# Start-up loads split over two queues, the first image's low half moved between engines, and the closing sequence of the vector engine reordered

A Trainium2 kernel in raw Bass, reviewed for correctness before it was run.

## The reference

~~~python
import numpy as np
import jax
import jax.numpy as jnp
def _softmax(x, axis=-1):
    return jax.nn.softmax(x, axis=axis)
def _gelu(x):
    return jax.nn.gelu(x, approximate=True)
def _silu(x):
    return jax.nn.silu(x)
def _sigmoid(x):
    return jax.nn.sigmoid(x)
def _layernorm(x, axis=-1, eps=1e-05):
    m = jnp.mean(x, axis=axis, keepdims=True)
    v = jnp.var(x, axis=axis, keepdims=True)
    return (x - m) / jnp.sqrt(v + eps)
def _scatter_add(tgt, idx, src, axis=0):
    return tgt.at[idx].add(src)
def _segment_sum(src, seg, n):
    return jax.ops.segment_sum(src, seg, n)
kernel_name = 'mk_conv_seq_d1_conv_nhwc256_r2_3cfb64'
def setup_inputs(seed: int=0):
    np.random.seed(seed)
    _w = jnp.asarray
    def _rec_inputs():
        import jax
        import jax.numpy as jnp
        _gk = jax.random.key(seed)
        x = -0.0003929 + 0.9999 * jax.random.normal(jax.random.fold_in(_gk, 1), (16, 32, 32, 128), jnp.float32)
        return x
    x = _rec_inputs()
    def _L0_conv_setup():
        import math
        import jax, jax.numpy as jnp
        import numpy as np
        B, H, W, C = (16, 32, 32, 128)
        _POS = [(-1, -1), (-1, 0), (-1, 1), (0, -1), (0, 0), (0, 1), (1, -1), (1, 0), (1, 1)]
        def _local_attn(hn, w_qkv, b_qkv):
            Bb, Hh, Ww, Cc = hn.shape
            qkv = jnp.einsum('bhwc,dc->bhwd', hn, w_qkv) + b_qkv
            q, k, v = jnp.split(qkv, 3, axis=-1)
            kp = jnp.pad(k, ((0, 0), (1, 1), (1, 1), (0, 0)))
            vp = jnp.pad(v, ((0, 0), (1, 1), (1, 1), (0, 0)))
            scale = 1.0 / math.sqrt(Cc)
            scores = jnp.stack([(q * kp[:, 1 + dy:1 + dy + Hh, 1 + dx:1 + dx + Ww, :]).sum(-1) for dy, dx in _POS], axis=-1) * scale
            w = jax.nn.softmax(scores, axis=-1)
            out = jnp.zeros_like(v)
            for i, (dy, dx) in enumerate(_POS):
                out = out + w[..., i:i + 1] * vp[:, 1 + dy:1 + dy + Hh, 1 + dx:1 + dx + Ww, :]
            return out
        key = jax.random.key(seed)
        ks = jax.random.split(key, 6)
        return {'h': jax.random.normal(ks[0], (B, H, W, C), jnp.float32), 'w_perc': jax.random.normal(ks[1], (3 * C, 1, 3, 3), jnp.float32) * 0.1, 'b_perc': jnp.zeros((3 * C,), jnp.float32), 'w_up1': jax.random.normal(ks[2], (2 * C, 3 * C, 1, 1), jnp.float32) * 0.02, 'b_up1': jnp.zeros((2 * C,), jnp.float32), 'w_up2': jax.random.normal(ks[3], (C, 2 * C, 1, 1), jnp.float32) * 0.02, 'b_up2': jnp.zeros((C,), jnp.float32), 'w_qkv': jax.random.normal(ks[4], (3 * C, C), jnp.float32) * 0.02, 'b_qkv': jnp.zeros((3 * C,), jnp.float32)}
    _L0_conv_all = _L0_conv_setup()
    _L0_conv_in = {k: v for k, v in _L0_conv_all.items() if k in ('w_perc', 'b_perc', 'w_up1', 'b_up1', 'w_up2', 'b_up2', 'w_qkv', 'b_qkv')}
    del _L0_conv_all
    return {'x': x, 'L0_conv_w_perc': _L0_conv_in['w_perc'], 'L0_conv_b_perc': _L0_conv_in['b_perc'], 'L0_conv_w_up1': _L0_conv_in['w_up1'], 'L0_conv_b_up1': _L0_conv_in['b_up1'], 'L0_conv_w_up2': _L0_conv_in['w_up2'], 'L0_conv_b_up2': _L0_conv_in['b_up2'], 'L0_conv_w_qkv': _L0_conv_in['w_qkv'], 'L0_conv_b_qkv': _L0_conv_in['b_qkv']}
def reference(x, L0_conv_w_perc, L0_conv_b_perc, L0_conv_w_up1, L0_conv_b_up1, L0_conv_w_up2, L0_conv_b_up2, L0_conv_w_qkv, L0_conv_b_qkv):
    import jax
    import jax.numpy as jnp
    def _L0_conv_ref(h, w_perc, b_perc, w_up1, b_up1, w_up2, b_up2, w_qkv, b_qkv):
        import math
        import jax, jax.numpy as jnp
        import numpy as np
        B, H, W, C = (16, 32, 32, 128)
        _POS = [(-1, -1), (-1, 0), (-1, 1), (0, -1), (0, 0), (0, 1), (1, -1), (1, 0), (1, 1)]
        def _local_attn(hn, w_qkv, b_qkv):
            Bb, Hh, Ww, Cc = hn.shape
            qkv = jnp.einsum('bhwc,dc->bhwd', hn, w_qkv) + b_qkv
            q, k, v = jnp.split(qkv, 3, axis=-1)
            kp = jnp.pad(k, ((0, 0), (1, 1), (1, 1), (0, 0)))
            vp = jnp.pad(v, ((0, 0), (1, 1), (1, 1), (0, 0)))
            scale = 1.0 / math.sqrt(Cc)
            scores = jnp.stack([(q * kp[:, 1 + dy:1 + dy + Hh, 1 + dx:1 + dx + Ww, :]).sum(-1) for dy, dx in _POS], axis=-1) * scale
            w = jax.nn.softmax(scores, axis=-1)
            out = jnp.zeros_like(v)
            for i, (dy, dx) in enumerate(_POS):
                out = out + w[..., i:i + 1] * vp[:, 1 + dy:1 + dy + Hh, 1 + dx:1 + dx + Ww, :]
            return out
        Cc = h.shape[-1]
        x = jnp.transpose(h, (0, 3, 1, 2))
        perceived = jax.lax.conv_general_dilated(x, w_perc, window_strides=(1, 1), padding='SAME', feature_group_count=Cc, dimension_numbers=('NCHW', 'OIHW', 'NCHW')) + b_perc[None, :, None, None]
        hid = jnp.einsum('bphw,dp->bdhw', perceived, w_up1[:, :, 0, 0]) + b_up1[None, :, None, None]
        hid = jax.nn.gelu(hid, approximate=False)
        dx = jnp.einsum('bdhw,cd->bchw', hid, w_up2[:, :, 0, 0]) + b_up2[None, :, None, None]
        x_new = x + dx
        h_new = jnp.transpose(x_new, (0, 2, 3, 1))
        h_attn = _local_attn(h_new, w_qkv, b_qkv)
        return h_new + h_attn
    def _gn(v, G=32, eps=1e-05):
        B_, H_, W_, C_ = v.shape
        g = v.reshape(B_, H_, W_, G, C_ // G)
        m = jnp.mean(g, axis=(1, 2, 4), keepdims=True)
        s = jnp.var(g, axis=(1, 2, 4), keepdims=True)
        return ((g - m) / jnp.sqrt(s + eps)).reshape(v.shape)
    def _ln_c(v, eps=1e-06):
        m = jnp.mean(v, axis=-1, keepdims=True)
        s = jnp.var(v, axis=-1, keepdims=True)
        return (v - m) / jnp.sqrt(s + eps)
    def _ln_t(v, eps=1e-05):
        m = jnp.mean(v, axis=-1, keepdims=True)
        s = jnp.var(v, axis=-1, keepdims=True)
        return (v - m) / jnp.sqrt(s + eps)
    def _to_tokens(v):
        B_, H_, W_, C_ = v.shape
        return v.reshape(B_, H_ * W_, C_)
    def _from_tokens(t, like):
        return t.reshape(like.shape)
    x = _L0_conv_ref(x, L0_conv_w_perc, L0_conv_b_perc, L0_conv_w_up1, L0_conv_b_up1, L0_conv_w_up2, L0_conv_b_up2, L0_conv_w_qkv, L0_conv_b_qkv)
    return x
_drawn_inputs = setup_inputs
def setup_inputs(seed=0):
    import zlib
    import numpy as np
    out = dict(_drawn_inputs(seed))
    spreads = {'L0_conv_b_perc': (0.0, 0.8),
     'L0_conv_b_up1': (0.0, 0.524),
     'L0_conv_b_up2': (0.0, 0.1),
     'L0_conv_b_qkv': (0.0, 0.1)}
    factors = {'L0_conv_w_perc': 3.011, 'L0_conv_w_up1': 2.804}
    for name, (base, spread) in spreads.items():
        noise = np.random.default_rng([zlib.crc32(name.encode()), seed]).standard_normal(out[name].shape)
        drawn = base * np.exp(spread * noise) if base else spread * noise
        out[name] = jnp.asarray(drawn.astype(out[name].dtype))
    for name, factor in factors.items():
        out[name] = (out[name] * factor).astype(out[name].dtype)
    return out
~~~

## The kernel before

This version passed the check below.

Parts that the change does not touch are left out, as marked.

~~~python
from contextlib import ExitStack
import numpy as np
import concourse.bass as bass
from concourse import mybir
from concourse.alu_op_type import AluOpType as ALU
ACT = mybir.ActivationFunctionType
AX = mybir.AxisListType
F32 = mybir.dt.float32
F32R = mybir.dt.float32r
BF16 = mybir.dt.bfloat16
P = 128
B, H, W, C = 16, 32, 32, 128
PIX = H * W
TR = P // W
T = H // TR
CH = 512
NCH = PIX // CH
HID = 2 * C
WINDOW = P + 2 * W
NZ = 5
NEAR = 3 * W
KEYS = NEAR + NZ
STEP = P
VT = C + 1
NEG = -1e30
SCALE = float(C) ** -0.5
K4 = 4
WIN = W // K4
S = H * WIN
NJ = 6
ROWW = WIN + 2
PLANE = H * ROWW
M_PLACE = {1: (0, 0), 3: (0, S), 2: (1, 0), 4: (1, S), 0: (2, 0), 5: (2, S)}
M_ORDER = (1, 3, 2, 4, 0, 5)
T_PLACE = {j: i for i, j in enumerate(M_ORDER)}
T_PARTS = (slice(0, 4), slice(4, 6))
def place(col):
    return col % K4 * WIN + col // K4
def window_masks(dtype):
# ... lines 40 to 59 left out
def build(nc, x_planes, x_rows, w_perc, b_perc, w1_c, b_up1, w2_c, b_up2, wqk_c, wv_c, b_qkv, ident_bf_c,
          mask_c, zero_c, out):
    with ExitStack() as ctx:
        def sb(name, shape, dt=F32):
            return ctx.enter_context(nc.sbuf_tensor(name, shape, dt))
        def sem(name):
            return ctx.enter_context(nc.semaphore(name))
        def psum(name, banks):
            return ctx.enter_context(nc.psum_tensor(name, [P, banks, CH], F32))
# ... lines 69 to 129 left out
        def o_of(i):
            return o_rows.get(i, o_sb) if isinstance(i, int) else o_sb
        def h_of(i, par):
            return h_last[:, :] if isinstance(i, int) and i == B - 1 else h_around[:, par, :]
        def v_of(i, par):
            return v_last[:, :, :] if isinstance(i, int) and i == B - 1 else v_sb[:, par, :, :]
        def by_row(a):
            return a.rearrange("p (d o) -> p d o", d=3)
        v_flat = v_sb[:, 0, :, :].rearrange("p t c -> p (t c)")
        y_flat = y[:, :, :, :].rearrange("p h k s -> p (h k s)")
        hid_flat = hid[:, :, :].rearrange("p h c -> p (h c)")
        m_flat, s_flat, work_flat = (a[:, :, :].rearrange("p b c -> p (b c)") for a in (m_ps, s_ps, work))
        tap0, sum02, mix02 = (by_row(a[:, 0:3 * HID]) for a in (q_sb, v_flat, o_sb))
        acc = [m_ps[:, :, 0:HID], by_row(work_flat[:, 0:3 * HID]), by_row(s_flat[:, 0:3 * HID])]
        diag = y_flat[:, 0:9 * P].rearrange("p (m d c) -> p m d c", m=3, d=3)
        end0 = by_row(ptc[:, :, :].rearrange("p t k -> p (t k)"))
        weff = {1: by_row(m_flat[:, 0:3 * HID]), 3: by_row(m_flat[:, 3 * HID:6 * HID]),
                2: by_row(hid_flat[:, 0:3 * HID]), 4: acc[1]}
        TAPS = (0, 2)
        first_in = sem("first_in")
        filters_in = sem("filters_in")
        ident_in = sem("ident_in")
        biases_in = sem("biases_in")
        weights_in = sem("weights_in")
        x_loaded = [sem(f"x_loaded{i}") for i in range(2)]
        xr_loaded = [sem(f"xr_loaded{i}") for i in range(2)]
        stored = [sem(f"stored{i}") for i in range(2)]
        zeroed = sem("zeroed")
        wt_ready = sem("wt_ready")
# ... lines 159 to 192 left out
        ru_done = sem("ru_done")
        y_part_done = sem("y_part_done")
        y_done = sem("y_done")
        h_done = sem("h_done")
# ... lines 197 to 201 left out
        pt_done = sem("pt_done")
        pt_moved = sem("pt_moved")
        pt_dve_done = sem("pt_dve_done")
        pt_pool_done = sem("pt_pool_done")
        o_done = sem("o_done")
        fcge_done = sem("fcge_done")
        tp_done = sem("tp_done")
        tlo_done = sem("tlo_done")
        hlo_done = sem("hlo_done")
        h_hi_done = sem("h_hi_done")
        h_lo_done = sem("h_lo_done")
        w2hi_done = sem("w2hi_done")
        wa_hi_done = sem("wa_hi_done")
        wa_lo_done = sem("wa_lo_done")
        w2lo_done = sem("w2lo_done")
        pn_done = sem("pn_done")
        V_PARTS = (range(0, 3), range(3, 6), range(6, 8))
        Z_PARTS = (((0, 0, 3), (1, 0, 1)), ((1, 1, 3), (2, 0, 2)))
        N_W = 7
        PLACED = TR * 3
        MOVED = PLACED * 16
        LATE = ((B - 3, 0), (B - 3, 1), (B - 2, 0), (B - 2, 1), (B - 1, 0))
        def p_blocks(row, tiles=range(T)):
            for dk in range(3):
                shift, near = divmod(row + dk - 1, TR)
                first, end = max(tiles[0], -shift), min(tiles[-1] + 1, T - shift)
                yield (slice(row * W, (row + 1) * W), slice(first, end), slice(dk * W, (dk + 1) * W),
                       slice(near * W, (near + 1) * W), slice(first + shift, end + shift),
                       slice((near + 2 - dk) * W, (near + 3 - dk) * W))
# ... lines 231 to 256 left out
        def s_bank(g):
            return s_ps[:, g, :].rearrange("p (t k) -> p t k", k=STEP)
        def is_image(n, i):
            return isinstance(n, int) and n == i
        def m_bank(n, half, b):
            if is_image(n, 0):
                return ((m_ps[:, 0, :], m_ps[:, 1, :], s_ps[:, 0, :]),
                        (work[:, 2, :], m_ps[:, 2, :], s_ps[:, 1, :]))[half][b]
            return m_ps[:, b, :]
        def m_count(n, half, b):
            return 2 * b + half + 1 if is_image(n, 0) else n * 6 + (3 * half + b + 1)
        def from_image(n, base):
            return not isinstance(n, int) or n >= base
        block = ctx.enter_context(nc.Block())
        @block.sync
        def _(sp):
            def load(dst, src, **kw):
                sp.dma_start(dst, src, **kw).then_inc(weights_in, 16)
            def load_planes(n, par):
                sp.dma_start(xp[:, par, :, :, :].rearrange("p k r w -> p (k r w)"), x_planes[n]).then_inc(
                    x_loaded[par], 16)
            def load_rows(n, par):
                sp.dma_start(xr[:, par, :], x_rows[n]).then_inc(xr_loaded[par], 16)
            sp.dma_start(w1T[:, :, :].rearrange("p m d -> p (m d)"), w1_c).then_inc(first_in, 16)
            load_planes(0, 0)
            load(w2T[:, :], w2_c)
            load(wqk_in[:, :, :].rearrange("p j c -> p (j c)"), wqk_c)
            load(wv_in[:, :], wv_c)
            load(bqk[:, :], b_qkv[0:2 * C].rearrange("(j p) -> p j", p=P), allow_slow_non_contiguous=True)
            load(bv[:, :], b_qkv[2 * C:3 * C].partition_broadcast(P))
            sp.dma_start(bp[:, :], b_perc.rearrange("(c m) -> c m", m=3)).then_inc(biases_in, 16)
            sp.dma_start(b1[:, :], b_up1.rearrange("(h p) -> p h", p=P),
                         allow_slow_non_contiguous=True).then_inc(biases_in, 16)
            sp.dma_start(b2[:, :], b_up2.rearrange("(p a) -> p a", a=1)).then_inc(biases_in, 16)
            load(mask_bf[:, :, :], mask_c)
            load(zeros[:, :, :], zero_c)
            load_planes(1, 1)
            load_rows(0, 0)
            load_rows(1, 1)
            def store_out(n):
                for g in range(2):
                    sp.wait_ge(o_done, n * 2 - 5 + g)
                    sp.dma_start(out[n - 3][:, g * CH:(g + 1) * CH],
                                 o_sb[:, g * CH:(g + 1) * CH]).then_inc(stored[g], 16)
            def store_late():
                for i, (n, g) in enumerate(LATE):
                    sp.wait_ge(o_done, (B - 3) * 2 + i + 1)
                    sp.dma_start(out[n][:, g * CH:(g + 1) * CH],
                                 o_of(n)[:, g * CH:(g + 1) * CH]).then_inc(stored[g], 16)
                for a in range(2):
                    cols = slice(CH + a * CH // 2, CH + (a + 1) * CH // 2)
                    sp.wait_ge(o_done, B * 2 + a)
                    sp.dma_start(out[B - 1][:, cols], o_of(B - 1)[:, cols]).then_inc(stored[1], 16)
            def move_p(n, par):
                if isinstance(n, int) and n == 2:
                    sp.wait_ge(zeroed, 5)
                sp.wait_ge(ptc_done, n * 2 - 2)
                for row in range(TR):
                    for rows, there, cols, to_rows, to_there, to_cols in p_blocks(row):
                        sp.dma_start(pt[to_rows, par, to_there, to_cols], ptc[rows, there, cols]).then_inc(pt_moved, 16)
            def body(n, par, conv, attn, store, more):
                if conv and (not isinstance(n, int) or n + 2 < B):
                    sp.wait_ge(ab_done, n * 2 + 2)
                    sp.wait_ge(fcge_done, n * 3 + 3)
                    load_planes(n + 2, par)
                if store:
                    move_p(n, par)
                if attn and (not isinstance(n, int) or n + 1 < B):
                    sp.wait_ge(h_done, n * 2)
                    load_rows(n + 1, 1 - par)
                if store and from_image(n, 3):
                    store_out(n)
            steady(sp, body, store_late)
            for g in range(2):
                sp.wait_ge(stored[g], 16 * (B + g))
        @block.tensor
        def _(pe):
            def keep_busy(count):
                for _ in range(count):
                    pe.matmul(work[:, 2, HID + 8:CH], w1T[:, 0, 0:P], w1T[:, 0, 8:HID], start=True, stop=True)
            def middle_tap():
                pe.wait_ge(first_in, 16)
                keep_busy(5)
                for dy in range(3):
                    pe.wait_ge(diag_done, 3 * dy + 3)
                    for m in range(3):
                        last = pe.matmul(acc[1][:, dy, :], diag[:, m, dy, :], w1T[:, m, :], start=(m == 0),
                                         stop=(m == 2))
                last.then_inc(tap1_done, 1)
            def small_weights():
                pe.wait_ge(weights_in, 16 * N_W)
                wq, wk = wqk_in[:, 0, :], wqk_in[:, 1, :]
# ... lines 349 to 352 left out
                for g in range(2):
                    for m in range(3):
                        last = pe.matmul(work[:, 2, g:g + 1], w1T[:, m, g * P:(g + 1) * P], bp[:, m:m + 1],
                                         start=(m == 0), stop=(m == 2))
                last.then_inc(b1_ready, 1)
# ... lines 358 to 374 left out
            def unit(n, par, i):
# ... lines 376 to 378 left out
                if half == 0 and i in (0, 4):
                    pe.wait_ge(thi_done, n * 2 + (1 if i == 0 else 2))
                    pe.wait_ge(tlo_done, n * 2 + (1 if i == 0 else 2))
                if col == 0 and half == 0 and is_image(n, 1):
                    pe.wait_ge((m13_done, ru_done, ru_done)[b], (1, 1, 2)[b])
# ... lines 384 to 412 left out
            def up(n):
                def add(c, w, half, h, **kw):
                    return pe.matmul(up_bank(n, c), w[:, half * C:(half + 1) * C], h[:, half, c * CH:(c + 1) * CH], **kw)
                pe.wait_ge(hhi_done, n * 2 - 1)
                pe.wait_ge(hlo_done, n * 2 - 1)
                if from_image(n, 2):
                    pe.wait_ge(z_done, n * 4 - 4)
                if is_image(n, 2):
                    pe.wait_ge(v_done, 3)
                for c in range(NCH):
                    add(c, w2hi, 0, hid_hi, start=True, stop=False)
                    add(c, w2lo, 0, hid_hi, start=False, stop=False)
                    add(c, w2hi, 0, hid_lo, start=False, stop=False)
                pe.wait_ge(hhi_done, n * 2)
                for c in range(NCH):
                    add(c, w2hi, 1, hid_hi, start=False, stop=False)
                    add(c, w2lo, 1, hid_hi, start=False, stop=False)
                pe.wait_ge(hlo_done, n * 2)
                for c in range(NCH):
                    add(c, w2hi, 1, hid_lo, start=False, stop=True).then_inc(up_ready, 1)
            def project_q(n, hp, c, b):
                cols = slice(W + c * CH, W + (c + 1) * CH)
                pe.matmul(work[:, b, :], wqk[:, :], h_of(n - 1, hp)[:, cols], start=True, stop=True).then_inc(q_ready, 1)
            def project_q_parts(n, c):
                if from_image(n, 2):
                    pe.wait_ge(rmax_done, n * 8 + (4 * c - 12))
                if from_image(n, 3):
                    pe.wait_ge(o_done, n * 2 + (c - 5))
                cols = slice(c * CH, (c + 1) * CH)
# ... lines 442 to 519 left out
            def body(n, par, conv, attn, store, more):
# ... lines 521 to 548 left out
                if attn:
# ... lines 550 to 554 left out
                    for g in range(2):
                        pe.wait_ge(q_done, n * 2 + (g - 1))
                        score(n, 1 - par, g)
                if not is_image(n, 1):
                    units(9, 10, 11)
            steady(pe, body, last_attention)
        @block.scalar
        def _(act):
            act.dma_start(wp[:, :, :, :], w_perc.rearrange("(c m) a y x -> c m (a y) x", m=3)).then_inc(filters_in, 16)
            act.dma_start(ident_bf[:, :], ident_bf_c).then_inc(ident_in, 16)
            def high_t(n, par):
                act.wait_ge(td_done, n * 4 + 4)
                act.wait_ge(tp_done, n * 2 + 2)
                for part in T_PARTS:
                    nc.scalar.copy(thi[:, par, part, :], t[:, part, :]).then_inc(thi_done, 1)
            def take_m13(n, half):
                act.wait_ge(m_ready, m_count(n, half, 0))
                if half or from_image(n, 1):
                    act.wait_ge(ru_done, n * 2 + half)
                nc.scalar.copy(m13[:, :], m_bank(n, half, 0)).then_inc(m13_done, 1)
            def gelu(n, half):
                act.wait_ge(y_part_done, n * 8 + (4 * half + 4))
                act.wait_ge(y_done, n * 2 + (half + 1))
                if isinstance(n, int) and n == 0:
                    act.wait_ge(b1_done, 1)
                if from_image(n, 1):
                    act.wait_ge(hlo_done, n * 2 + (half - 1))
                nc.scalar.activation(hid[:, half, :].rearrange("p (r k s) -> p k r s", k=K4, s=WIN),
                                     y[:, half, :, :].rearrange("p k (r s) -> p k r s", s=WIN), ACT.Gelu,
                                     bias=b1eff[:, half:half + 1]).then_inc(hid_done, 1)
            def high_hid(n, half):
                act.wait_ge(hid_done, n * 2 + (half + 1))
                if from_image(n, 1):
                    act.wait_ge(up_ready, n * 2)
                nc.scalar.copy(hid_hi[:, half, :], hid[:, half, :]).then_inc(hhi_done, 1)
            def first_products(i):
                for dy in range(3):
                    nc.scalar.activation(acc[i][:, dy, :], w1T[:, 0, :], ACT.Copy,
                                         scale=wg[:, 0, dy, i:i + 1]).then_inc(first_done, 1)
            def prime_gelu():
                nc.scalar.activation(primer[:, :], w1T[:, 0, 0:1], ACT.Gelu).then_inc(primed, 1)
            def prime_exp():
                act.wait_ge(primed, B + 1)
                nc.scalar.activation(primer[:, :], w1T[:, 0, 0:1], ACT.Exp).then_inc(primed, 1)
            act.wait_ge(zeroed, 1)
            nc.scalar.activation(primer[:, :], h_around[:, 0, 0:1], ACT.Gelu).then_inc(primed, 1)
            act.wait_ge(first_in, 16)
            act.wait_ge(filters_done, 1)
            for i in TAPS:
                first_products(i)
            act.wait_ge(ident_in, 16)
            for dy in range(3):
                for m in range(3):
                    nc.scalar.activation(diag[:, m, dy, :], ident_bf[:, :], ACT.Copy,
                                         scale=wg[:, m, dy, 1:2]).then_inc(diag_done, 1)
            act.wait_ge(acc_done, 6)
# ... lines 611 to 630 left out
            nc.scalar.copy(w2hi[:, :], w2T[:, :]).then_inc(w2hi_done, 1)
            def place(hp, row, tiles=range(T)):
                for rows, there, cols, to_rows, to_there, to_cols in p_blocks(row, tiles):
                    nc.scalar.copy(pt[to_rows, hp, to_there, to_cols], ptc[rows, there, cols]).then_inc(pt_done, 1)
# ... lines 635 to 654 left out
            def last_gelu():
                half, rows = H // 2, S // 2
                for c in range(NCH):
                    act.wait_ge(y_part_done, B * 8)
                    act.wait_ge(y_done, B * 2 + c)
                    if c == 0:
                        act.wait_ge(hlo_done, B * 2 - 2)
                    nc.scalar.activation(hid[:, 1, c * CH:(c + 1) * CH].rearrange("p (r k s) -> p k r s", k=K4, s=WIN),
                                         y[:, 1, :, c * rows:(c + 1) * rows].rearrange("p k (r s) -> p k r s", s=WIN),
# ... lines 664 to 759 left out
                        exp(n, i)
                if conv:
                    prime_gelu()
            steady(act, body, last)
        @block.vector
        def _(dve):
            dve.wait_ge(filters_in, 16)
            nc.vector.tensor_scalar(wg[:, :, :, :], wp[:, :, :, :], -1 / 6, None, ALU.mult).then_inc(filters_done, 1)
            dve.wait_ge(filters_done, 1)
            dve.wait_ge(first_in, 16)
            def rows(a):
                return a.rearrange("p (r w) -> p r w", w=WIN)
            def transform_ab(n, par):
                d1, d2, d3, d4 = (xp[:, par, k, :, 1:WIN + 1] for k in range(K4))
                dve.wait_ge(x_loaded[par], n * 8 + (8 if par else 16))
                if from_image(n, 1):
                    dve.wait_ge(tlo_done, n * 2)
                nc.vector.scalar_tensor_tensor(out=rows(ab[:, 0, :]), in0=d2, scalar=-4.0, in1=d4, op0=ALU.mult,
                                               op1=ALU.add).then_inc(ab_done, 1)
# ... lines 779 to 786 left out
            def low_t(n, par):
                for i, part in enumerate(T_PARTS):
                    dve.wait_ge(thi_done, n * 2 + (i + 1))
                    nc.vector.tensor_tensor(tlo[:, par, part, :], t[:, part, :], thi[:, par, part, :].bitcast(F32),
                                            ALU.subtract).then_inc(tlo_done, 1)
            def low_h(n, hp):
                for c in range(NCH):
                    cols = slice(c * CH, (c + 1) * CH)
                    dve.wait_ge(h_hi_done, n * 2 + (c - 1))
                    if from_image(n, 2):
                        dve.wait_ge(q_ready, n * 2 - 2)
                    nc.vector.tensor_tensor(h_lo[:, cols], h_of(n - 1, hp)[:, W + c * CH:W + (c + 1) * CH],
                                            h_hi[:, cols].bitcast(F32), ALU.subtract).then_inc(h_lo_done, 1)
            def low_weights(j, k):
                dve.wait_ge(whi_done, k)
                nc.vector.tensor_tensor(wlo[:, j, :, :], weff[j], whi[:, j, :, :].bitcast(F32),
                                        ALU.subtract).then_inc(wlo_dve_done, 1)
            def low_end(j, tap, by, k):
                dve.wait_ge(whi_done, k)
                nc.vector.scalar_tensor_tensor(out=wlo[:, j, :, :], in0=tap, scalar=by,
                                               in1=whi[:, j, :, :].bitcast(F32), op0=ALU.mult,
                                               op1=ALU.subtract).then_inc(wlo_dve_done, 1)
            for k, i in enumerate(TAPS):
                for m in (1, 2):
                    for dy in range(3):
                        if m == 1:
                            dve.wait_ge(first_done, dy + 1 if k == 0 else 6)
                        else:
                            dve.wait_ge(acc_done, 6 * k + dy + 1)
                        to = tap0 if i == 0 and m == 2 else acc[i]
                        nc.vector.scalar_tensor_tensor(out=to[:, dy, :], in0=w1T[:, m, :],
                                                       scalar=wg[:, m, dy, i:i + 1], in1=acc[i][:, dy, :],
                                                       op0=ALU.mult, op1=ALU.add).then_inc(acc_done, 1)
                        if k == 1 and m == 2 and dy == 0:
                            transform_ab(0, 0)
            transform(0, 0)
# ... lines 823 to 840 left out
            nc.vector.scalar_tensor_tensor(out=weff[3], in0=acc[1], scalar=-0.5, in1=mix02, op0=ALU.mult,
                                           op1=ALU.subtract).then_inc(weff_done, 1)
            nc.vector.tensor_tensor(weff[2], sum02, acc[1], ALU.subtract).then_inc(weff_done, 1)
            low_weights(3, 4)
            dve.wait_ge(weff_done, 3)
            nc.vector.scalar_tensor_tensor(out=weff[4], in0=acc[1], scalar=0.5, in1=mix02, op0=ALU.mult,
                                           op1=ALU.subtract).then_inc(weff_done, 1)
            low_weights(2, 5)
            low_weights(4, 6)
# ... lines 850 to 852 left out
            def combine(n, half):
# ... lines 854 to 856 left out
                if half or from_image(n, 1):
                    dve.wait_ge(y_part_done, n * 8 + 4 * half)
                nc.vector.tensor_tensor(ps_sb[:, :], m13[:, :], m_bank(n, half, 1), ALU.add).then_inc(ps_done, 1)
                nc.vector.tensor_tensor(ru_sb[:, :], m13[:, :], m_bank(n, half, 1), ALU.subtract).then_inc(ru_done, 1)
            def combine_y(n, half):
                i = half + 1
# ... lines 863 to 865 left out
                dve.wait_ge(ps_done, n * 2 + i)
                nc.vector.tensor_tensor(y[:, half, 0, :], p, s, ALU.add).then_inc(y_part_done, 1)
                nc.vector.scalar_tensor_tensor(out=y[:, half, 2, :], in0=s, scalar=4.0, in1=p, op0=ALU.mult,
                                               op1=ALU.add).then_inc(y_part_done, 1)
                dve.wait_ge(ru_done, n * 2 + i)
                nc.vector.scalar_tensor_tensor(out=y[:, half, 3, :], in0=u, scalar=8.0, in1=r, op0=ALU.mult,
                                               op1=ALU.add).then_inc(y_part_done, 1)
                nc.vector.scalar_tensor_tensor(out=y[:, half, 1, :], in0=u, scalar=2.0, in1=r, op0=ALU.mult,
                                               op1=ALU.add).then_inc(y_part_done, 1)
            def finish_y(n, half):
                dve.wait_ge(m_ready, m_count(n, half, 2))
                dve.wait_ge(y_part_done, n * 8 + (4 * half + 3))
                y03 = y[:, half, 0:4:3, :]
                nc.vector.tensor_tensor(y03, y03, m_bank(n, half, 2).rearrange("p (k s) -> p k s", k=2),
# ... lines 880 to 918 left out
            def turn_p(n, g):
# ... lines 920 to 926 left out
                nc.vector.transpose(ptc[:, tiles, :], p_sb[:, tiles, 0:NEAR]).then_inc(ptc_done, 1)
            def add_h(n, hp, g):
                cols = slice(g * CH, (g + 1) * CH)
                dve.wait_ge(o_ready, n * 2 + (g - 5))
                if from_image(n, 4) and not (isinstance(n, int) and n > B):
                    dve.wait_ge(stored[g], n * 16 - 48)
                nc.vector.tensor_tensor(o_of(n - 3)[:, cols], o_bank(n, g), h_of(n - 3, hp)[:, W + g * CH:W + (g + 1) * CH],
                                        ALU.add).then_inc(o_done, 1)
            def place(hp, row, tiles=range(T)):
                for rows, there, cols, to_rows, to_there, to_cols in p_blocks(row, tiles):
                    nc.vector.tensor_copy(pt[to_rows, hp, to_there, to_cols],
                                          ptc[rows, there, cols]).then_inc(pt_dve_done, 1)
            def finish_last_y():
                dve.wait_ge(m_ready, B * 6)
                dve.wait_ge(y_part_done, B * 8 - 1)
                sums = m_ps[:, 2, :].rearrange("p (k s) -> p k s", k=2)
                for c in range(NCH):
# ... lines 944 to 946 left out
            def last():
# ... lines 948 to 952 left out
                dve.wait_ge(o_ready, n * 2 - 6)
                place(0, 3)
                take_v(n, hp, 0)
                place(0, 2)
                add_zero_keys(n, 0, (0,))
                last_row_max(0, 1, (0, 1, 2))
# ... lines 959 to 962 left out
                last_row_max(1, 3, (0, 1))
                sums(n, 0)
                add_zero_keys(n, 1, (1,))
                last_row_max(1, 4, (2, 3))
                take_v(n, hp, 2)
                turn_p(n, 0)
                sums(n, 1)
                dve.wait_ge(ptc_done, n * 2 - 1)
                dve.wait_ge(o_ready, n * 2 - 4)
                for row in (2, 3):
                    place(1, row, range(0, 4))
                turn_p(n, 1)
                add_h(n, 1, 1)
                dve.wait_ge(ptc_done, n * 2)
                place(1, 2, range(4, 8))
                add_both_h()
                add_h(n + 2, 1, 0)
                add_last_h()
            def add_both_h():
                n = B + 1
                dve.wait_ge(o_ready, n * 2 - 4)
                nc.vector.tensor_tensor(o_of(n - 3).rearrange("p (g c) -> p g c", g=2), m_ps[:, 1:3, :],
                                        h_of(n - 3, 0)[:, W:W + PIX].rearrange("p (g c) -> p g c", g=2),
                                        ALU.add).then_inc(o_done, 2)
            def add_last_h():
                n, hp = B + 2, 1
# ... lines 989 to 994 left out
            def sum_h(n, par, parts=range(NCH)):
                if from_image(n, 3) and not is_last(n):
                    dve.wait_ge(o_done, n * 2 - 4)
                dve.wait_ge(xr_loaded[1 - par], n * 8 + (8 if par else 0))
                for c in parts:
                    cols = slice(c * CH, (c + 1) * CH)
# ... lines 1001 to 1010 left out
            def body(n, par, conv, attn, store, more):
                if is_image(n, 0):
                    transform_ab(1, 1)
                    transform(1, 1)
                    combine(0, 0)
                    low_t(1, 1)
                    combine_y(0, 0)
                    finish_y(0, 0)
                    combine(0, 1)
                    combine_y(0, 1)
                    finish_y(0, 1)
                    return
                if is_image(n, 1):
                    combine(1, 0)
                    combine_y(1, 0)
                    transform_ab(2, 0)
                    finish_y(1, 0)
                    sum_h(1, 1)
                    low_h(1, 0)
                    transform(2, 0)
                    combine(1, 1)
                    low_t(2, 0)
                    combine_y(1, 1)
                    finish_y(1, 1)
                    softmax_front(1, 1)
# ... lines 1036 to 1041 left out
                    return
                if is_image(n, 2):
                    turn_p(1, 1)
                    low_h(2, 1)
# ... lines 1046 to 1120 left out
        def _(pool):
# ... lines 1122 to 1126 left out
            def differences(n, par):
                def plane(k, shift=0):
                    return xp[:, par, k, :, 1 + shift:WIN + 1 + shift]
                def rows(a):
                    return a.rearrange("p (r w) -> p r w", w=WIN)
                pool.wait_ge(x_loaded[par], n * 8 + (8 if par else 16))
                if from_image(n, 1):
                    pool.wait_ge(td_done, n * 4)
                nc.gpsimd.tensor_tensor(fc[:, :, :].rearrange("p a (r w) -> p a r w", w=WIN),
                                        xp[:, par, 2:4, :, 1:WIN + 1], xp[:, par, 0:2, :, 1:WIN + 1],
                                        ALU.subtract).then_inc(fcge_done, 1)
                nc.gpsimd.tensor_tensor(rows(ge[:, 0, :]), plane(3, -1), plane(1), ALU.subtract).then_inc(fcge_done, 1)
                nc.gpsimd.tensor_tensor(rows(ge[:, 1, :]), plane(0, 1), plane(2), ALU.subtract).then_inc(fcge_done, 1)
            def sums_ab(n):
                pool.wait_ge(ab_done, n * 2 + 2)
                nc.gpsimd.tensor_tensor(t[:, T_PLACE[1], :], ab[:, 0, :], ab[:, 1, :], ALU.add).then_inc(tp_done, 1)
                nc.gpsimd.tensor_tensor(t[:, T_PLACE[2], :], ab[:, 0, :], ab[:, 1, :],
                                        ALU.subtract).then_inc(tp_done, 1)
            def low_t(n, par, i):
                part = T_PARTS[i]
                pool.wait_ge(thi_done, n * 2 + (i + 1))
                nc.gpsimd.tensor_tensor(tlo[:, par, part, :], t[:, part, :], thi[:, par, part, :].bitcast(F32),
                                        ALU.subtract).then_inc(tlo_done, 1)
            def low_hid(n, half):
                pool.wait_ge(hhi_done, n * 2 + (half + 1))
                if from_image(n, 1):
                    pool.wait_ge(up_ready, n * 2)
                nc.gpsimd.tensor_tensor(hid_lo[:, half, :], hid[:, half, :], hid_hi[:, half, :].bitcast(F32),
                                        ALU.subtract).then_inc(hlo_done, 1)
            def normalise(n, g):
                tiles = slice(4 * g, 4 * g + 4)
                pool.wait_ge(rsum_done, n * 2 + (g - 1))
                nc.gpsimd.tensor_tensor(p_sb[:, tiles, 0:NEAR], p_sb[:, tiles, 0:NEAR],
                                        rsum[:, tiles].unsqueeze(2).to_broadcast([P, 4, NEAR]),
                                        ALU.mult).then_inc(pn_done, 1)
            differences(0, 0)
            sums_ab(0)
            for i in range(len(T_PARTS)):
                low_t(0, 0, i)
            pool.wait_ge(whi_done, 1)
            pool.wait_ge(end0_done, 1)
            nc.gpsimd.tensor_tensor(wlo[:, 0, :, :], end0, whi[:, 0, :, :].bitcast(F32),
                                    ALU.subtract).then_inc(wlo_done, 1)
            differences(1, 1)
            pool.wait_ge(w2hi_done, 1)
            nc.gpsimd.tensor_tensor(w2lo[:, :], w2T[:, :], w2hi[:, :].bitcast(F32), ALU.subtract).then_inc(w2lo_done, 1)
            pool.wait_ge(wt_copied, 1)
            pool.wait_ge(wa_hi_done, 1)
            nc.gpsimd.tensor_tensor(wqk_lo[:, :], wqk[:, :], wqk_hi[:, :].bitcast(F32),
                                    ALU.subtract).then_inc(wa_lo_done, 1)
            def body(n, par, conv, attn, store, more):
                if is_image(n, 0):
                    sums_ab(1)
                    differences(2, 0)
                    pool.wait_ge(y_part_done, 8)
                    low_hid(0, 0)
                    return
                if is_image(n, 1):
                    low_hid(0, 1)
                    sums_ab(2)
                    differences(3, 1)
                    pool.wait_ge(y_part_done, 16)
                    low_hid(1, 0)
                    low_hid(1, 1)
                    normalise(1, 0)
                    normalise(1, 1)
                    sums_ab(3)
                    return
                if is_image(n, 3):
                    low_hid(2, 1)
                    sums_ab(4)
                elif not is_image(n, 2):
                    if more:
                        sums_ab(n + 1)
                    if attn:
                        low_hid(n - 1, 1)
                if conv and (not isinstance(n, int) or n + 2 < B):
                    pool.wait_ge(tlo_done, n * 2 + 4)
                    differences(n + 2, par)
                if more:
# ... lines 1207 to 1210 left out
            def last():
                for g in range(2):
                    normalise(B, g)
                pool.wait_ge(ptc_done, B * 2)
                pool.wait_ge(o_ready, B * 2 - 4)
                for rows, there, cols, to_rows, to_there, to_cols in p_blocks(3, range(4, 8)):
                    nc.gpsimd.tensor_copy(pt[to_rows, 1, to_there, to_cols],
                                          ptc[rows, there, cols]).then_inc(pt_pool_done, 1)
            steady(pool, body, last)
_INS = ["x", "L0_conv_w_perc", "L0_conv_b_perc", "L0_conv_w_up1", "L0_conv_b_up1", "L0_conv_w_up2",
        "L0_conv_b_up2", "L0_conv_w_qkv", "L0_conv_b_qkv"]
def kernel(**inputs):
# ... lines 1223 to 1246 left out
    args = [nc.dram_tensor(name, a.shape, mybir.dt.from_np(a.dtype), kind="ExternalInput").ap()
            for name, a in arrays.items()]
    out = nc.dram_tensor("out", (B, C, PIX), F32, kind="ExternalOutput").ap()
# ... lines 1250 to 1254 left out
~~~

## The change

The change shortens the kernel's two ends. At the start, the first weight matrix arrives in three pieces with a semaphore each, and the first image planes load from the Activation queue, so the tap products begin sooner. For image 0, the vector engine takes over the low part of the second hidden half from the Pool engine. At the end, the vector engine puts `turn_p` ahead of a `place`, and the last `place` and `add_both_h` steps ahead of an older output add, so that the final attention matmuls get their operands earlier.

~~~diff
--- before.py
+++ after.py
@@ -145,9 +145,9 @@
         end0 = by_row(ptc[:, :, :].rearrange("p t k -> p (t k)"))
         weff = {1: by_row(m_flat[:, 0:3 * HID]), 3: by_row(m_flat[:, 3 * HID:6 * HID]),
                 2: by_row(hid_flat[:, 0:3 * HID]), 4: acc[1]}
         TAPS = (0, 2)
-        first_in = sem("first_in")
+        w1_in = [sem(f"w1_in{m}") for m in range(3)]
         filters_in = sem("filters_in")
         ident_in = sem("ident_in")
         biases_in = sem("biases_in")
         weights_in = sem("weights_in")
@@ -207,8 +207,9 @@
         fcge_done = sem("fcge_done")
         tp_done = sem("tp_done")
         tlo_done = sem("tlo_done")
         hlo_done = sem("hlo_done")
+        hlo_dve_done = sem("hlo_dve_done")
         h_hi_done = sem("h_hi_done")
         h_lo_done = sem("h_lo_done")
         w2hi_done = sem("w2hi_done")
         wa_hi_done = sem("wa_hi_done")
@@ -276,10 +277,10 @@
                 sp.dma_start(xp[:, par, :, :, :].rearrange("p k r w -> p (k r w)"), x_planes[n]).then_inc(
                     x_loaded[par], 16)
             def load_rows(n, par):
                 sp.dma_start(xr[:, par, :], x_rows[n]).then_inc(xr_loaded[par], 16)
-            sp.dma_start(w1T[:, :, :].rearrange("p m d -> p (m d)"), w1_c).then_inc(first_in, 16)
-            load_planes(0, 0)
+            for m in range(3):
+                sp.dma_start(w1T[:, m, :], w1_c[:, m * HID:(m + 1) * HID]).then_inc(w1_in[m], 16)
             load(w2T[:, :], w2_c)
             load(wqk_in[:, :, :].rearrange("p j c -> p (j c)"), wqk_c)
             load(wv_in[:, :], wv_c)
             load(bqk[:, :], b_qkv[0:2 * C].rearrange("(j p) -> p j", p=P), allow_slow_non_contiguous=True)
@@ -334,10 +335,12 @@
             def keep_busy(count):
                 for _ in range(count):
                     pe.matmul(work[:, 2, HID + 8:CH], w1T[:, 0, 0:P], w1T[:, 0, 8:HID], start=True, stop=True)
             def middle_tap():
-                pe.wait_ge(first_in, 16)
-                keep_busy(5)
+                pe.wait_ge(w1_in[0], 16)
+                keep_busy(6)
+                for m in (1, 2):
+                    pe.wait_ge(w1_in[m], 16)
                 for dy in range(3):
                     pe.wait_ge(diag_done, 3 * dy + 3)
                     for m in range(3):
                         last = pe.matmul(acc[1][:, dy, :], diag[:, m, dy, :], w1T[:, m, :], start=(m == 0),
@@ -426,9 +429,12 @@
                 pe.wait_ge(hhi_done, n * 2)
                 for c in range(NCH):
                     add(c, w2hi, 1, hid_hi, start=False, stop=False)
                     add(c, w2lo, 1, hid_hi, start=False, stop=False)
-                pe.wait_ge(hlo_done, n * 2)
+                if is_image(n, 1):
+                    pe.wait_ge(hlo_dve_done, 1)
+                else:
+                    pe.wait_ge(hlo_done, n * 2)
                 for c in range(NCH):
                     add(c, w2hi, 1, hid_lo, start=False, stop=True).then_inc(up_ready, 1)
             def project_q(n, hp, c, b):
                 cols = slice(W + c * CH, W + (c + 1) * CH)
@@ -560,8 +566,9 @@
             steady(pe, body, last_attention)
         @block.scalar
         def _(act):
             act.dma_start(wp[:, :, :, :], w_perc.rearrange("(c m) a y x -> c m (a y) x", m=3)).then_inc(filters_in, 16)
+            act.dma_start(xp[:, 0, :, :, :].rearrange("p k r w -> p (k r w)"), x_planes[0]).then_inc(x_loaded[0], 16)
             act.dma_start(ident_bf[:, :], ident_bf_c).then_inc(ident_in, 16)
             def high_t(n, par):
                 act.wait_ge(td_done, n * 4 + 4)
                 act.wait_ge(tp_done, n * 2 + 2)
@@ -576,9 +583,11 @@
                 act.wait_ge(y_part_done, n * 8 + (4 * half + 4))
                 act.wait_ge(y_done, n * 2 + (half + 1))
                 if isinstance(n, int) and n == 0:
                     act.wait_ge(b1_done, 1)
-                if from_image(n, 1):
+                if is_image(n, 1) and half:
+                    act.wait_ge(hlo_dve_done, 1)
+                elif from_image(n, 1):
                     act.wait_ge(hlo_done, n * 2 + (half - 1))
                 nc.scalar.activation(hid[:, half, :].rearrange("p (r k s) -> p k r s", k=K4, s=WIN),
                                      y[:, half, :, :].rearrange("p k (r s) -> p k r s", s=WIN), ACT.Gelu,
                                      bias=b1eff[:, half:half + 1]).then_inc(hid_done, 1)
@@ -597,9 +606,9 @@
                 act.wait_ge(primed, B + 1)
                 nc.scalar.activation(primer[:, :], w1T[:, 0, 0:1], ACT.Exp).then_inc(primed, 1)
             act.wait_ge(zeroed, 1)
             nc.scalar.activation(primer[:, :], h_around[:, 0, 0:1], ACT.Gelu).then_inc(primed, 1)
-            act.wait_ge(first_in, 16)
+            act.wait_ge(w1_in[0], 16)
             act.wait_ge(filters_done, 1)
             for i in TAPS:
                 first_products(i)
             act.wait_ge(ident_in, 16)
@@ -765,9 +774,8 @@
         def _(dve):
             dve.wait_ge(filters_in, 16)
             nc.vector.tensor_scalar(wg[:, :, :, :], wp[:, :, :, :], -1 / 6, None, ALU.mult).then_inc(filters_done, 1)
             dve.wait_ge(filters_done, 1)
-            dve.wait_ge(first_in, 16)
             def rows(a):
                 return a.rearrange("p (r w) -> p r w", w=WIN)
             def transform_ab(n, par):
                 d1, d2, d3, d4 = (xp[:, par, k, :, 1:WIN + 1] for k in range(K4))
@@ -796,8 +804,12 @@
                     if from_image(n, 2):
                         dve.wait_ge(q_ready, n * 2 - 2)
                     nc.vector.tensor_tensor(h_lo[:, cols], h_of(n - 1, hp)[:, W + c * CH:W + (c + 1) * CH],
                                             h_hi[:, cols].bitcast(F32), ALU.subtract).then_inc(h_lo_done, 1)
+            def low_hid_first():
+                dve.wait_ge(hhi_done, 2)
+                nc.vector.tensor_tensor(hid_lo[:, 1, :], hid[:, 1, :], hid_hi[:, 1, :].bitcast(F32),
+                                        ALU.subtract).then_inc(hlo_dve_done, 1)
             def low_weights(j, k):
                 dve.wait_ge(whi_done, k)
                 nc.vector.tensor_tensor(wlo[:, j, :, :], weff[j], whi[:, j, :, :].bitcast(F32),
                                         ALU.subtract).then_inc(wlo_dve_done, 1)
@@ -807,8 +819,9 @@
                                                in1=whi[:, j, :, :].bitcast(F32), op0=ALU.mult,
                                                op1=ALU.subtract).then_inc(wlo_dve_done, 1)
             for k, i in enumerate(TAPS):
                 for m in (1, 2):
+                    dve.wait_ge(w1_in[m], 16)
                     for dy in range(3):
                         if m == 1:
                             dve.wait_ge(first_done, dy + 1 if k == 0 else 6)
                         else:
@@ -968,15 +981,15 @@
                 turn_p(n, 0)
                 sums(n, 1)
                 dve.wait_ge(ptc_done, n * 2 - 1)
                 dve.wait_ge(o_ready, n * 2 - 4)
-                for row in (2, 3):
-                    place(1, row, range(0, 4))
+                place(1, 2, range(0, 4))
                 turn_p(n, 1)
-                add_h(n, 1, 1)
+                place(1, 3, range(0, 4))
                 dve.wait_ge(ptc_done, n * 2)
                 place(1, 2, range(4, 8))
                 add_both_h()
+                add_h(n, 1, 1)
                 add_h(n + 2, 1, 0)
                 add_last_h()
             def add_both_h():
                 n = B + 1
@@ -1022,8 +1035,9 @@
                     return
                 if is_image(n, 1):
                     combine(1, 0)
                     combine_y(1, 0)
+                    low_hid_first()
                     transform_ab(2, 0)
                     finish_y(1, 0)
                     sum_h(1, 1)
                     low_h(1, 0)
@@ -1151,9 +1165,9 @@
                 pool.wait_ge(hhi_done, n * 2 + (half + 1))
                 if from_image(n, 1):
                     pool.wait_ge(up_ready, n * 2)
                 nc.gpsimd.tensor_tensor(hid_lo[:, half, :], hid[:, half, :], hid_hi[:, half, :].bitcast(F32),
-                                        ALU.subtract).then_inc(hlo_done, 1)
+                                        ALU.subtract).then_inc(hlo_done, 2 if is_image(n, 0) else 1)
             def normalise(n, g):
                 tiles = slice(4 * g, 4 * g + 4)
                 pool.wait_ge(rsum_done, n * 2 + (g - 1))
                 nc.gpsimd.tensor_tensor(p_sb[:, tiles, 0:NEAR], p_sb[:, tiles, 0:NEAR],
@@ -1176,14 +1190,14 @@
                                     ALU.subtract).then_inc(wa_lo_done, 1)
             def body(n, par, conv, attn, store, more):
                 if is_image(n, 0):
                     sums_ab(1)
+                    pool.wait_ge(y_part_done, 4)
                     differences(2, 0)
                     pool.wait_ge(y_part_done, 8)
                     low_hid(0, 0)
                     return
                 if is_image(n, 1):
-                    low_hid(0, 1)
                     sums_ab(2)
                     differences(3, 1)
                     pool.wait_ge(y_part_done, 16)
                     low_hid(1, 0)
~~~

## The check

The check is the build for the chip, then a run in the instruction-level simulator with its race detector on. The run must end, and the outputs must be finite and agree with the reference within bounds. The ways it can end:

A. it passes
B. a data race: two accesses to the same memory (SBUF, PSUM or DRAM) that nothing orders, a PSUM bank conflict among them
C. a semaphore race: a wait that different increments can meet, or an increment or clear that is not ordered with a wait and can change what the wait sees
D. deadlock or hang: instructions wait on each other for ever, whether the build finds the cycle, the simulator stops, or the run times out
E. NaN or inf turns up in an output or on the way
F. wrong values: finite, but they differ from the reference by more than the check allows
G. a read of memory that was never written or still holds another tile's data, or an access out of bounds
H. the build refuses the kernel: no space, an operand or instruction that the hardware rules do not allow, or a check of the builder such as low-precision accumulation
I. the chip stops the program with an error

## The review, before the run

**Least trusted: `o_done` in the vector engine's `last()`, with B = 16 and n = 16.** `add_h(n, 1, 1)` writes the second half of image 13 into `o_of(13)[:, 512:1024]` and adds 1 to `o_done`. `add_both_h()` writes both halves of image 14 and adds 2. SP consumes in the order of the unchanged `LATE = ((B - 3, 0), (B - 3, 1), (B - 2, 0), ...)`, waiting with `sp.wait_ge(o_done, (B - 3) * 2 + i + 1)`.

- Before: image 13 half 0 makes 27. `add_h(16,1,1)` makes 28, `add_both_h` 30, `add_h(18,1,0)` 31, and the last two adds 32 and 33. SP waits 27, 28, 29, 30, 31, 32, 33, so each store follows its writer.
- After: `add_both_h` runs first and takes the count from 27 to 29. `add_h(16,1,1)` then makes 30.
- SP's second late store, (13, 1), waits for 28, so it is released at 29, before `add_h(16,1,1)` has written those columns. No other wait in `store_late` protects it.

The DMA read of `o_of(13)[:, CH:2*CH]` and the DVE write of the same bytes are therefore unordered. DVE may win on time, since DMA start-up is slow, but a race detector judges ordering. If the DMA wins, the old contents of the buffer go out.

A second effect follows. `add_h` waits on `stored[1]` at 16·16−48 = 208, and the early store also increments `stored[1]`. That increment is no longer ordered after the wait. The data access comes before the completion increment, so the data race should appear first.

Hidden PE waits on `o_done` for PSUM reuse could misfire in the same way. If PE needed 28 before producing the image 14 result that `add_both_h` waits for, the move would deadlock. No visible line shows such a wait.

**Rest of the reorder.** `place(1, 3, range(0, 4))` reads `ptc` tiles 0–3, while `turn_p(n, 1)` writes tiles 4–7. The order of the `pt_dve_done` increments is unchanged. Safe.

**`hlo_done` accounting.** Pool's `low_hid(0, 0)` now adds 2 and `low_hid(0, 1)` is gone, so image 1 still moves the count to 3 and 4. PE `up(1)` needs 1 and then `hlo_dve_done`. `gelu(1, 0)` needs 1 and `gelu(1, 1)` needs `hlo_dve_done`. Later thresholds hold.

**`hid_lo[:, 1, :]` reuse.** The DVE write comes before PE's wait on `hlo_dve_done`, then `up_ready` 2, then Pool `low_hid(1, 1)` and ACT `high_hid(1, 1)`. Ordered transitively.

**Possible cycle through `low_hid_first`.** It waits for `hhi_done` 2, which needs `gelu(0, 1)` and `finish_y(0, 1)`, both fed by image 0. PE must issue image 1's half 0 units before `up(1)`. The `unit` waits for image 1's half 0 depend only on `thi_done`, `tlo_done`, `m13_done` and `ru_done`, which is consistent, but the PE and ACT body order is partly out of sight.

**Pool's new `pool.wait_ge(y_part_done, 4)`.** `combine_y(0, 0)` needs `differences(1, 1)` and `sums_ab(1)`, both earlier in Pool order. No cycle.

**Weight pieces.** ACT reads only `w1T[:, 0]` and waits on `w1_in[0]`. DVE waits on `w1_in[m]` before reading `w1T[:, m]`. `keep_busy` reads only piece 0, and PE waits for pieces 1 and 2 before `middle_tap`'s matmuls. Slices `m * HID` match the `[P, 3, HID]` layout.

**`x_loaded[0]` from two queues.** SP's load of image 2 waits for `ab_done` 2 and `fcge_done` 3. Both come after waits on `x_loaded[0]` at 16, so the increments stay ordered.

**Numerics and shapes.** `low_hid_first` is the same subtraction on another engine. No new layout or dtype appears.

Chances: A 4%, B 77%, C 7%, D 6%, E 0.5%, F 3.5%, G 1%, H 0.5%, I 0.5%.

Forecast: B.

## The result

The version failed with a data race.

~~~text
RaceCondition: Single-core race (core 0)
READ(o_sb) without proper synchronization with prior op WRITE(o_sb) which is DVE instruction #917, but this READ is only synchronized with DVE instructions through #916. The current op is SDMA packets on HWDGE queue of SP (qSPDynamicHW) engines 0,1,2,3,4,5,6,7,8,9,10,11,12,13,14,15 (#239 on engine 0).
Prior Instruction I-3621 : DVE TensorTensor wait:S[stored1]>=208 out=[dt.float32@o_sb_set+512:[[1024, 128], [1, 512]]] in=[dt.float32@work_set:[[1536, 128], [1, 512]], dt.float32@h_around_set+1632:[[2176, 128], [1, 512]]] op=AluOpType.add  update:S[o_done]++1
Current Instruction I-281 :  SP DMACopy wait:S[o_done]>=28 out=[dt.float32@out_set+1704448:[[1024, 128], [1, 512]]] in=[dt.float32@o_sb_set+512:[[1024, 128], [1, 512]]] queue=qSPDynamicHW mode=Copy oob_is_err=True cce_op=AluOpType.bypass single_packet=False ant_dge_precooked=True  update:S[stored1]+=16
~~~

## The repair

A later version passed the same check. Against the failing version:

~~~diff
--- before.py
+++ after.py
@@ -981,20 +981,20 @@
                 turn_p(n, 0)
                 sums(n, 1)
                 dve.wait_ge(ptc_done, n * 2 - 1)
                 dve.wait_ge(o_ready, n * 2 - 4)
                 place(1, 2, range(0, 4))
                 turn_p(n, 1)
                 place(1, 3, range(0, 4))
                 dve.wait_ge(ptc_done, n * 2)
                 place(1, 2, range(4, 8))
+                add_h(n, 1, 1)
                 add_both_h()
-                add_h(n, 1, 1)
                 add_h(n + 2, 1, 0)
                 add_last_h()
             def add_both_h():
                 n = B + 1
                 dve.wait_ge(o_ready, n * 2 - 4)
                 nc.vector.tensor_tensor(o_of(n - 3).rearrange("p (g c) -> p g c", g=2), m_ps[:, 1:3, :],
                                         h_of(n - 3, 0)[:, W:W + PIX].rearrange("p (g c) -> p g c", g=2),
                                         ALU.add).then_inc(o_done, 2)
             def add_last_h():
~~~

## Why

**The fault.** The changed lines are in the vector engine's `last()`, where `add_both_h()` now stands before `add_h(n, 1, 1)`. SP's store list was left as it was: `LATE = ((B - 3, 0), (B - 3, 1), (B - 2, 0), ...)`, waiting with `sp.wait_ge(o_done, (B - 3) * 2 + i + 1)`.

`o_done` is a plain counter. SP reads a value of it as "this particular half is written", which holds only while DVE adds to it in the order in which SP stores.

With B = 16 and n = 16, thirteen images of two halves and the first half of image 13 bring the count to 27.

| | next adds | count after each |
|---|---|---|
| before | `add_h(16, 1, 1)`, `add_both_h()` | 28, 30 |
| after | `add_both_h()`, `add_h(16, 1, 1)` | 29, 30 |

SP's entry i = 1 is the second half of image 13. It waits for 26 + 1 + 1 = 28. After the change 28 is passed when `add_both_h()` adds 2 for image 14, while the writer of image 13's second half is still the next step in DVE's program.

**The message matches term by term.**
- The write waits for `stored1` at 208, which is `n * 16 - 48` with n = 16. It adds 1 to `o_done` and writes `o_sb` from column 512.
- Its second input starts at 1632 = 1088 + 32 + 512, which is parity 1, `W + CH`. This is `add_h(16, 1, 1)`.
- The DMA waits for `o_done` at 28. Its DRAM offset 1704448 is 13 · 131072 + 512, so it stores the second half of image 13 from the same `o_sb` columns.
- "only synchronized with DVE instructions through #916", with the write at #917, fits a release by the add just in front.

**The repair.** It puts `add_h(n, 1, 1)` back in front of `add_both_h()` and changes nothing else. The count again passes 28 at the add that fills the bytes, so the store follows its writer. This is a cure and not a silencing, because the missing order itself is restored. The price is that `add_both_h` starts one add later than the change wanted.

**What has nothing to do with it.** The repaired version keeps the split `w1_in` semaphores, the load of image 0 from the Activation queue, `low_hid_first` with `hlo_dve_done`, Pool's increment of 2, and the new order of `place(1, 2, ...)`, `turn_p(n, 1)` and `place(1, 3, ...)`. It passed, so none of these makes this check fail.

Keeping the new DVE order and moving `(B - 3, 1)` in `LATE` behind the two halves of image 14 would make the `o_done` counts fit: 28 and 29 for image 14, both met at 29, and 30 for image 13. It would not be enough by the visible code. The store of image 14's second half could then add to `stored[1]` before `add_h(16, 1, 1)` has passed its wait for 208, so that wait could be met partly by the wrong store while image 12's store is still in flight. Not run.

**Not settled.** The run stopped at this first race, so it does not show whether the output would have been wrong, or whether the reorder would have upset another user of `o_done` in the lines left out.

## On a chip

The missing order is real on a chip too: if the DMA reads first, the second half of `out[13]` receives all or part of what `o_sb` held before, which by the `stored[1]` wait and `store_out` should be image 12's half. The Trainium skill's "DMA: Bandwidth & Descriptors" puts HWDGE's first byte at about 600 ns, and its "VectorE: DVE Perf Modes" formula gives an add of 512 fp32 elements from PSUM about 660 ns, so neither side is sure to win. This rests on the code and those figures; no run on a chip is shown.

## The review in hindsight

The forecast was right in letter, place and values. The deciding step was to write the `o_done` count before and after the move and lay it beside the unchanged `LATE` waits: "SP's second late store, (13, 1), waits for 28, so it is released at 29, before `add_h(16,1,1)` has written those columns." The tool message names exactly this pair. Asking whether any other wait in `store_late` covered the bytes closed the case.

One statement left out a relevant line. On PE waiting for 28 it says "No visible line shows such a wait." `project_q_parts` contains `pe.wait_ge(o_done, n * 2 + (c - 5))`, which is 28 for n = 16, c = 1. Whether it is called with those values is not visible. A fuller wording was that a PE wait on `o_done` of that form exists and its last trip cannot be seen.

"DVE may win on time, since DMA start-up is slow" also leaned towards DVE without numbers; the figures for the two are close. Neither point touched the forecast.

## What to carry to other kernels

When steps that increment one shared counter are reordered, write out the count after each step and check every wait on that counter for which writer now satisfies it. A wait for "at least k" names a buffer only while the producers run in the order that the consumer assumes. An increment of 2 makes this worse, since it can jump past the value that stood for another step. If the consumer's list is moved together with the producers, or the moved step gets its own semaphore, check also the counters that the consumer increments and the producers wait on, such as `stored[1]` here, for increments that now come early.
